# A change to a kernel

A Trainium2 kernel in Tile. Each change is traced through the code before it is run; then its result is given, and at the end why.

## The kernel

This version passes the check below. Parts that the changes do not touch are left out, as marked.

~~~python
from contextlib import ExitStack
import concourse.bass as bass
import concourse.tile as tile
from concourse import mybir
from concourse.masks import make_identity
from concourse._compat import with_exitstack
FP = mybir.dt.float32
AF = mybir.ActivationFunctionType
ALU = mybir.AluOpType
AX = mybir.AxisListType
P = 128
N = 64
D = 512
K = D // P
H = 8
TT = 2
T = TT * P
F = D // 2
EPS = 1e-5
@with_exitstack
def kernel_body(ctx: ExitStack, tc: tile.TileContext, a: dict, out: bass.AP):
    nc = tc.nc
    x_d, adj_d, adjT_d = a["x"], a["adj"], a["adjT"]
    n_tok = x_d.shape[0]
    n_blk = n_tok // T
    const = ctx.enter_context(tc.tile_pool(name="const", bufs=1))
    wpool = ctx.enter_context(tc.tile_pool(name="weights", bufs=1))
    big = ctx.enter_context(tc.tile_pool(name="big", bufs=2))
    med = ctx.enter_context(tc.tile_pool(name="med", bufs=3))
    snap = ctx.enter_context(tc.tile_pool(name="snap", bufs=2))
    small = ctx.enter_context(tc.tile_pool(name="small", bufs=3))
    ps_tr = ctx.enter_context(tc.tile_pool(name="ps_tr", bufs=2, space=bass.MemoryType.PSUM))
    ps_mm = ctx.enter_context(tc.tile_pool(name="ps_mm", bufs=4, space=bass.MemoryType.PSUM))
    ps_sc = ctx.enter_context(tc.tile_pool(name="ps_sc", bufs=2, space=bass.MemoryType.PSUM))
    def tokens(ap):
        return ap.rearrange("(t p) d -> p t d", p=P)
    def rows(b: int):
        return slice(b * T, (b + 1) * T)
    def load_x(b: int, source, stage: int):
        x = big.tile([P, TT, D], FP, tag="x", name=f"x{stage}_{b}", bufs=4)
        nc.sync.dma_start(x, tokens(source))
        return x
    def load_adjT(b: int, stage: int):
        adjT = med.tile([P, TT, N], FP, tag="adjT", name=f"adjT{stage}_{b}")
        nc.sync.dma_start(adjT, tokens(adjT_d[rows(b), :]))
        return adjT
    def load_adjq(b: int):
        adjq = med.tile([P, TT, 2, N], FP, tag="adjq", name=f"adjq_{b}")
        aq = adj_d[rows(b), :].rearrange("(t g q) j -> q t g j", g=2, q=N)
        for g in range(2):
            nc.sync.dma_start(adjq[g * N : (g + 1) * N], aq)
        return adjq
    B11, B21, B22, T1, T2, T4, T3 = range(7)
    quarters = ((B11, T3), (B21, B22))
    def slot(place: int, name: str):
        return wpool.tile([P, 7, 2, F], FP, tag=f"w{place}", name=name)
    def formed(w, engine):
        engine.tensor_tensor(w[:, T1], w[:, T3], w[:, B11], ALU.subtract)
        engine.tensor_tensor(w[:, T2], w[:, B22], w[:, T1], ALU.subtract)
        engine.tensor_tensor(w[:, T4], w[:, B21], w[:, T2], ALU.subtract)
        engine.tensor_tensor(w[:, T3], w[:, B22], w[:, T3], ALU.subtract)
    def fetched(name: str, place: int, queue):
        w = slot(place, name)
        for i in range(2):
            for j in range(2):
                queue.dma_start(
                    w[:, quarters[i][j]],
                    a[name][i * F : (i + 1) * F, j * F : (j + 1) * F].rearrange(
                        "(k p) o -> p k o", p=P
                    ),
                )
        return w
    def weight(name: str, place: int, queue):
        w = fetched(name, place, queue)
        formed(w, nc.gpsimd)
        return w
    def column(name: str):
        c = const.tile([P, K], FP, tag=name, name=name)
        nc.sync.dma_start(c, a[name])
        return c
    def row(name: str):
        r = const.tile([P, D], FP, tag=name, name=name)
        nc.sync.dma_start(r, a[name].to_broadcast([P, D]))
        return r
    def factor(ap, which: str, layer: int, queue):
        w = slot({"q": 4, "k": 5}[which], f"{which}_{layer}")
        w = w.rearrange("p s k o -> p (s k o)")[:, : K * D].rearrange("p (k o) -> p k o", k=K)
        for k in range(K):
            queue.dma_start(w[:, k, :], ap[k * P : (k + 1) * P, :])
        return w
    first = load_x(0, x_d[rows(0), :], 0), load_adjT(0, 0)
    f0 = [
        factor(a["L0_Wqk"][:, i * D : (i + 1) * D], c, 0, queue)
        for i, (c, queue) in enumerate((("q", nc.scalar), ("k", nc.sync)))
    ]
    w0v = fetched("L0_Wv", 1, nc.scalar)
    mcol = const.tile([P, n_tok // P], FP, tag="mcol", name="mcol")
    nc.sync.dma_start(mcol, a["maskcol"])
    b1q, b1k, b2q, b2k = (column(n) for n in ("L1_bq", "L1_bk", "L2_bq", "L2_bk"))
    b1v = row("L1_bv")
    ident = const.tile([P, P], FP, tag="ident", name="ident")
    make_identity(nc, ident)
    ones_bd = const.tile([P, P], FP, tag="ones_bd", name="ones_bd")
    nc.gpsimd.memset(ones_bd, 0.0)
    eye = const.tile([P, N], FP, tag="eye", name="eye")
    for g in range(2):
# ... lines 107 to 109 left out
    neghalf = const.tile([P, TT], FP, tag="neghalf", name="neghalf")
    nc.gpsimd.memset(neghalf, -0.5)
    def norm(x, name: str):
        stats = small.tile([P, TT, 6], FP, tag="stats", name=f"stats_{name}")
        mv = small.tile([P, TT, 2], FP, tag="mv", name=f"mv_{name}")
# ... lines 115 to 117 left out
        ve = small.tile([P, TT], FP, tag="ve", name=f"ve_{name}")
        nc.vector.tensor_scalar(ve, mv[:, :, 1], EPS, None, ALU.add)
        rstd = small.tile([P, TT], FP, tag="rstd", name=f"rstd_{name}")
        nc.gpsimd.tensor_tensor(rstd, ve, neghalf, ALU.pow)
        nmr = small.tile([P, TT], FP, tag="nmr", name=f"nmr_{name}")
        nc.vector.scalar_tensor_tensor(nmr, mv[:, :, 0], -1.0, rstd, ALU.mult, ALU.mult)
        hs = []
        for t in range(TT):
            h = med.tile([P, D], FP, tag="h", name=f"h_{name}_{t}", bufs=6)
# ... lines 127 to 131 left out
    def transposed(hs, name: str):
        hT = big.tile([P, K, T], FP, tag="hT", name=f"hT_{name}")
        for t, h in enumerate(hs):
            pt = ps_tr.tile([P, K, P], FP, tag="tr", name=f"tr_{name}_{t}")
            for k in range(K):
                nc.tensor.transpose(pt[:, k, :], h[:, k * P : (k + 1) * P], ident)
            ht = hT[:, :, t * P : (t + 1) * P]
            if t % 2:
                nc.scalar.copy(ht, pt)
            else:
                nc.vector.tensor_copy(ht, pt)
        return hT
    def norm_T(x, name: str):
        hs = norm(x, name)
        return hs, transposed(hs, name)
    def sums(hT, name: str, places=("S", "S")):
        A11, A12, A21, A22 = (
            hT[:, j * 2 : (j + 1) * 2, i * P : (i + 1) * P] for i in range(2) for j in range(2)
        )
        (S1, S2), (S3, S4) = (
            (s[:, 0], s[:, 1])
            for s in (
                med.tile([P, 2, 2, P], FP, tag=tag, name=f"S{i}_{name}", bufs=6 if tag == "S" else 3)
                for i, tag in enumerate(places)
            )
        )
        nc.gpsimd.tensor_tensor(S1, A21, A22, ALU.add)
        nc.gpsimd.tensor_tensor(S2, S1, A11, ALU.subtract)
        nc.gpsimd.tensor_tensor(S4, A12, S2, ALU.subtract)
        nc.gpsimd.tensor_tensor(S3, A11, A21, ALU.subtract)
        return {1: (A11, B11), 4: (A22, T4), 5: (S1, T1), 6: (S2, T2),
                2: (A12, B21), 3: (S4, B22), 7: (S3, T3)}
    class Product:
        def __init__(self, name: str, feature_major: bool = False):
            self.name, self.feature_major = name, feature_major
            ab = ps_mm.tile([P, 2, F], FP, tag="mm", name=f"ab_{name}")
            dc = ps_mm.tile([P, 2, F], FP, tag="mm", name=f"dc_{name}")
            self.a, self.b, self.d, self.c = ab[:, 0], ab[:, 1], dc[:, 0], dc[:, 1]
            self.begun = set()
        def add(self, which: int, ops, w, last: bool = True):
            dst, key = {
                1: (self.a, "a"), 2: (self.a, "a"), 6: (self.b, "a"), 7: (self.b, "a"),
                4: (self.d, "d"), 5: (self.c, "d"), 3: (self.c, "d"),
            }[which]
            left, place = ops[which]
            for k in range(2):
                if self.feature_major:
                    for m in range(2):
                        nc.tensor.matmul(
                            dst[:, m * P : (m + 1) * P],
                            w[:, place, k, m * P : (m + 1) * P], left[:, k, :],
                            start=key not in self.begun, stop=last and k == 1, skip_group_check=True,
                        )
                        self.begun.add(key)
                else:
                    nc.tensor.matmul(
                        dst, left[:, k, :], w[:, place, k, :],
                        start=key not in self.begun, stop=last and k == 1, skip_group_check=True,
                    )
                    self.begun.add(key)
        def early(self, ops, w, which, last: bool = True):
            for i in which:
                self.add(i, ops, w, last)
        def temp(self, tag):
            return snap.tile([P, F], FP, tag=tag, name=f"{tag}_{self.name}")
        def first(self, ops, w):
            self.early(ops, w, (1, 6))
            self.keep_ab()
        def second(self, ops, w, bias=None):
            self.early(ops, w, (5, 4))
            self.keep_dc(bias)
        def keep_ab(self):
            self.p1, self.u2 = self.temp("p1"), self.temp("u2")
            nc.scalar.copy(self.p1, self.a)
            nc.vector.tensor_tensor(self.u2, self.b, self.p1, ALU.add)
        def keep_dc(self, bias=None):
            self.p5, self.u3 = self.temp("p5"), self.temp("u3")
            if bias is None:
                nc.scalar.copy(self.p5, self.c)
            else:
                for m in range(2):
                    f = slice(m * P, (m + 1) * P)
                    nc.scalar.activation(
                        self.p5[:, f], self.c[:, f], AF.Identity, bias=bias[:, 2 + m : 3 + m]
                    )
        def late(self, ops, w, last: bool = True):
            for i in (2, 7, 3):
                self.add(i, ops, w, last)
        def store(self, y):
            nc.scalar.copy(y[:, 0, :F], self.a)
            nc.vector.tensor_tensor(self.u3, self.b, self.p1, ALU.add)
            nc.vector.tensor_tensor(y[:, 1, :F], self.d, self.u3, ALU.add)
            nc.vector.tensor_tensor(y[:, 0, F:], self.c, self.u2, ALU.add)
            nc.gpsimd.tensor_tensor(y[:, 1, F:], self.u3, self.p5, ALU.add)
        def store_T(self, y, bias):
            nc.vector.tensor_tensor(self.u3, self.b, self.p1, ALU.add)
            for m in range(2):
# ... lines 229 to 247 left out
            )
        def add_to(self, x):
            nc.gpsimd.tensor_tensor(x[:, 0, F:], self.u2, x[:, 0, F:], ALU.add)
            nc.gpsimd.tensor_tensor(x[:, 1, F:], self.p5, x[:, 1, F:], ALU.add)
            nc.vector.tensor_tensor(self.u3, self.b, self.p1, ALU.add)
            nc.gpsimd.tensor_tensor(x[:, 1, :F], self.u3, x[:, 1, :F], ALU.add)
            nc.vector.tensor_tensor(x[:, 0, F:], self.c, x[:, 0, F:], ALU.add)
            nc.vector.tensor_tensor(x[:, 0, :F], self.a, x[:, 0, :F], ALU.add)
            nc.vector.tensor_tensor(x[:, 1, :F], self.d, x[:, 1, :F], ALU.add)
            nc.gpsimd.tensor_tensor(x[:, 1, F:], self.u3, x[:, 1, F:], ALU.add)
    def side_by_side(*parts, between=()):
        between = iter(between)
        made = []
        for ops, w, bias, store, name in parts:
            p = Product(name, bias is not None)
            p.first(ops, w)
            if not made:
                for act in next(between, ()):
                    act()
            p.second(ops, w, bias)
            made.append(p)
        for p, (ops, w, bias, store, name) in zip(made, parts):
            for act in next(between, ()):
                act()
            p.late(ops, w)
            store(p)
        for acts in between:
            for act in acts:
                act()
    def products(uT, vT, name: str):
        ps = ps_sc.tile([P, TT, N], FP, tag="sc", name=f"sc_{name}")
        for t in range(TT):
            for k in range(K):
                for g in range(2):
                    c = slice(t * P + g * N, t * P + (g + 1) * N)
                    nc.tensor.matmul(
                        ps[g * N : (g + 1) * N, t, :], uT[:, k, c], vT[:, k, c],
                        start=(k == 0), stop=(k == K - 1), skip_group_check=True,
                    )
        return ps
    half = [slice(g * N, (g + 1) * N) for g in range(2)]
    def neighbour_sums(ps, e, us):
        for t in range(TT):
            for g in range(2):
                nc.tensor.matmul(
                    ps[t][half[g ^ t]], e[half[g], t, :], us[t][half[g]], start=True, stop=True
                )
        return [(0, slice(0, P), slice(0, P))] + [(1, half[g], half[1 - g]) for g in range(2)]
    def graph_sums(e, cols: int, name: str):
        ps = ps_sc.tile([P, cols], FP, tag="sc", name=f"sm_{name}")
        nc.tensor.matmul(ps, ones_bd, e, start=True, stop=True)
        return ps
    def reciprocals(e, name: str):
        den = graph_sums(e.rearrange("p t i -> p (t i)"), TT * N, name)
        r = small.tile([P, TT, N], FP, tag="r", name=f"r_{name}", bufs=2)
        nc.vector.reciprocal(r.rearrange("p t i -> p (t i)"), den)
        return r
    def transpose_weight(w, name: str):
        pts = [ps_mm.tile([P, K, P], FP, tag="mm", name=f"tw_{name}_{m}") for m in range(K)]
        for k in range(K):
            for m, pt in enumerate(pts):
                nc.tensor.transpose(pt[:, k, :], w[:, k, m * P : (m + 1) * P], ident)
        for m, pt in enumerate(pts):
            flat = pt.rearrange("p k i -> p (k i)")
            if m % 2:
                nc.scalar.copy(w[:, m, :], flat)
            else:
                nc.vector.tensor_copy(w[:, m, :], flat)
    def folded(aT, bT, layer: int, place: int):
        m = slot(place, f"fold{layer}")
        for i in range(K):
            pm = ps_mm.tile([P, D], FP, tag="mm", name=f"pf_{layer}_{i}")
            for k in range(K):
                nc.tensor.matmul(
                    pm, aT[:, k, i * P : (i + 1) * P], bT[:, k, :],
                    start=(k == 0), stop=(k == K - 1),
                )
            nc.scalar.copy(m[:, quarters[i // 2][0], i % 2, :], pm[:, :F])
            nc.vector.tensor_copy(m[:, quarters[i // 2][1], i % 2, :], pm[:, F:])
        return m
    def setup0():
        transpose_weight(f0[1], "k0")
        m = folded(*f0, 0, 0)
        formed(m, nc.vector)
        msc = const.tile([P, n_tok // P], FP, tag="msc", name="msc")
        nc.vector.tensor_scalar(msc, mcol, -(float(D) ** -0.5), None, ALU.mult)
        return m, msc
    def setup1():
        w1v = fetched("L1_Wv", 3, nc.sync)
        qT, kT = (factor(a[f"L1_W{c}"], c, 1, nc.sync) for c in "qk")
        for w, c in zip((qT, kT), "qk"):
            transpose_weight(w, f"{c}1")
        m = folded(kT, qT, 1, 2)
        formed(m, nc.gpsimd)
        pu = ps_sc.tile([P, K], FP, tag="sc", name="pu1")
        for i in range(K):
            for k in range(K):
                nc.tensor.matmul(
                    pu[:, i : i + 1], qT[:, k, i * P : (i + 1) * P], b1k[:, k : k + 1],
                    start=(k == 0), stop=(k == K - 1),
                )
        u = const.tile([P, K], FP, tag="u1", name="u1")
        nc.vector.tensor_copy(u, pu)
        bqr = med.tile([P, K, P], FP, tag="pT", name="bqr", bufs=3)
        nc.vector.tensor_copy(bqr, b1q.unsqueeze(2).to_broadcast([P, K, P]))
        pc = ps_mm.tile([P, D], FP, tag="mm", name="pc1")
        for k in range(K):
            nc.tensor.matmul(pc, bqr[:, k, :], kT[:, k, :], start=(k == 0), stop=(k == K - 1))
        c = const.tile([P, D], FP, tag="u30", name="c1")
        nc.scalar.copy(c, pc)
        pd = ps_sc.tile([P, 1], FP, tag="sc", name="pd1")
        for k in range(K):
            nc.tensor.matmul(
                pd, bqr[:, k, :], b1k[:, k : k + 1], start=(k == 0), stop=(k == K - 1)
            )
        d = const.tile([P, 1], FP, tag="d1", name="d1")
        nc.vector.tensor_copy(d, pd)
        formed(w1v, nc.gpsimd)
        return m, u, c, d, w1v, [weight(f"L2_W{c}", 4 + i, nc.sync) for i, c in enumerate("qk")]
    made1 = []
    def layer0_values(b: int, hT):
        ops = sums(hT, f"0_{b}")
        gv = big.tile([P, 2, TT, D], FP, tag="qk", name=f"gv_{b}")
        return ops, gv, (ops, w0v, None, lambda p: p.store(gv[:, 1]), f"v0_{b}")
    def layer0(b: int, x, adjT, hs, hT, between, ready=None):
        ops, gv, *part = ready or layer0_values(b, hT)
        am = small.tile([P, TT, N], FP, tag="am", name=f"am_{b}", bufs=2)
        nc.gpsimd.tensor_tensor(
            am,
            adjT,
            mcol[:, b * TT : (b + 1) * TT].unsqueeze(2).to_broadcast([P, TT, N]),
            ALU.mult,
        )
        pa = [ps_tr.tile([P, D], FP, tag="tr", name=f"pa_{b}_{t}") for t in range(TT)]
        aggs = [
            med.tile([P, D], FP, tag="agg", name=f"agg_{b}_{t}", bufs=2) for t in range(TT)
        ]
        for t, to, at in neighbour_sums(pa, am, hs):
            nc.scalar.copy(aggs[t][to], pa[t][at])
        side_by_side(
            (ops, m0, None, lambda p: p.store(gv[:, 0]), f"g0_{b}"), *part, between=between
        )
        w = small.tile([P, TT], FP, tag="w", name=f"w_{b}")
        for t in range(TT):
            nc.vector.scalar_tensor_tensor(
                aggs[t], gv[:, 0, t, :], msc[:, b * TT + t : b * TT + t + 1], aggs[t],
                ALU.mult, ALU.mult, accum_out=w[:, t : t + 1],
            )
        wd = small.tile([P, TT, N], FP, tag="e", name=f"wd_{b}")
        nc.vector.tensor_tensor(
            wd,
            eye.unsqueeze(1).to_broadcast([P, TT, N]),
            w.unsqueeze(2).to_broadcast([P, TT, N]),
            ALU.mult,
        )
        return x, gv, w, wd
    def layer0_end(b: int, x, gv, w, wd):
        wrow = graph_sums(wd.rearrange("p t i -> p (t i)"), TT * N, f"w_{b}")
        mn = small.tile([P, TT], FP, tag="mx0", name=f"mn0_{b}")
        nc.vector.tensor_reduce(
            mn, wrow.rearrange("p (t i) -> p t i", t=TT), AX.X, ALU.min
        )
        nc.vector.tensor_tensor(w, w, mn, ALU.subtract)
        tot = small.tile([P, TT], FP, tag="tot", name=f"tot_{b}")
        for t in range(TT):
            nc.scalar.activation(
                wd[:, t, :], wrow[:, t * N : (t + 1) * N], AF.Exp, bias=mn[:, t : t + 1],
                scale=-1.0, accum_out=tot[:, t : t + 1],
            )
        ex = small.tile([P, TT], FP, tag="ex", name=f"ex_{b}")
        nc.scalar.activation(ex, w, AF.Exp, scale=-1.0)
        att = small.tile([P, TT], FP, tag="att", name=f"att_{b}")
        nc.vector.reciprocal(att, tot)
        nc.vector.tensor_tensor(att, att, ex, ALU.mult)
        for t in range(TT):
            nc.vector.scalar_tensor_tensor(
                x[:, t, :], gv[:, 1, t, :], att[:, t : t + 1], x[:, t, :], ALU.mult, ALU.add
            )
    def layer1(b: int, x, adjT, hs, hT, between):
        if not made1:
            made1.extend(setup1())
        m1, u1, c1, d1, w1v = made1[:5]
        ops = sums(hT, f"1_{b}")
        gT = big.tile([P, K, T], FP, tag="qk", name=f"gT_{b}")
        v = big.tile([P, TT, D], FP, tag="v", name=f"v1_{b}")
        side_by_side(
            (ops, m1, u1, lambda p: p.store_T(gT, u1), f"g1_{b}"),
            (ops, w1v, None, lambda p: p.store(v), f"v1_{b}"),
            between=between,
        )
        be = small.tile([P, TT], FP, tag="be", name=f"be_{b}")
        for t in range(TT):
            hc = med.tile([P, D], FP, tag="agg", name=f"hc_{b}_{t}", bufs=2)
            nc.vector.scalar_tensor_tensor(
                hc, hs[t], 1.0, c1, ALU.mult, ALU.mult, accum_out=be[:, t : t + 1]
            )
        nc.vector.tensor_scalar(be, be, d1, None, ALU.add)
        s = products(gT, hT, f"1_{b}")
        e = small.tile([P, TT, N], FP, tag="e", name=f"e1_{b}")
        for t in range(TT):
            nc.scalar.activation(e[:, t, :], s[:, t, :], AF.Exp, bias=be[:, t : t + 1])
        nc.vector.tensor_tensor(e, e, adjT, ALU.mult)
        return v, e
    def layer1_end(b: int, x, v, e, to):
        po = [ps_sc.tile([P, D], FP, tag="sc", name=f"po1_{b}_{t}") for t in range(TT)]
        den = [ps_tr.tile([P, 1], FP, tag="tr", name=f"den1_{b}_{t}") for t in range(TT)]
        for t in range(TT):
            for g in range(2):
                nc.tensor.matmul(
                    den[t][half[g ^ t]], e[half[g], t, :], ones_bd[half[g], g * N : g * N + 1],
                    start=True, stop=True,
                )
        parts = neighbour_sums(po, e, [v[:, t, :] for t in range(TT)])
        r = small.tile([P, TT], FP, tag="r1", name=f"r1_{b}")
        for t in range(TT):
            nc.vector.reciprocal(r[:, t : t + 1], den[t])
        for t, out_at, at in parts:
            nc.vector.scalar_tensor_tensor(
                x[out_at, t, :], po[t][at], r[at, t : t + 1], x[out_at, t, :], ALU.mult, ALU.add
            )
        nc.sync.dma_start(tokens(to), x)
    hq = H // 2
    def setup2():
        bvc = const.tile([P, K], FP, tag="b2v", name="b2v")
        nc.sync.dma_start(bvc, a["L2_bv"].rearrange("o (k p) -> p (o k)", p=P))
        bo = const.tile([P, D], FP, tag="b2o", name="b2o")
        nc.sync.dma_start(bo, a["L2_bo"].to_broadcast([P, D]))
        wv, wo = fetched("L2_Wv", 0, nc.sync), fetched("L2_Wo", 1, nc.sync)
        yield bo, wv, wo
        formed(wv, nc.gpsimd)
        yield
        bvr = med.tile([P, K, P], FP, tag="pT", name="bvr2", bufs=3)
        nc.vector.tensor_copy(bvr, bvc.unsqueeze(2).to_broadcast([P, K, P]))
        pb = ps_mm.tile([P, 2, F], FP, tag="mm", name="pb2")
        for j in range(2):
            for k in range(K):
                nc.tensor.matmul(
                    pb[:, j, :], bvr[:, k, :], wo[:, quarters[k // 2][j], k % 2, :],
                    start=(k == 0), stop=(k == K - 1),
                )
        nc.vector.tensor_tensor(bo, pb.rearrange("p j f -> p (j f)"), bo, ALU.add)
        formed(wo, nc.gpsimd)
        yield
    def layer2_in(b: int, hT, between=()):
        ops = sums(hT, f"2_{b}")
        qk = big.tile([P, 2, K, T], FP, tag="qk", name=f"qk_{b}")
        side_by_side(*(
            (ops, w, bias, lambda p, i=i, bias=bias: p.store_T(qk[:, i], bias), f"{'qk'[i]}2_{b}")
            for i, (w, bias) in enumerate(zip(made1[5], (b2q, b2k)))
        ), between=between)
        return qk, ops
    def values(b: int, ops):
        p = Product(f"v2_{b}")
        p.first(ops, made2[1])
        p.second(ops, made2[1])
        yield
        p.late(ops, made2[1])
        v = big.tile([P, TT, D], FP, tag="v", name=f"v2_{b}")
        p.store(v)
        yield v
    def layer2_scores(b: int, adjq, qk):
        ss = [
            ps_sc.tile([P, TT, hq // 2, 2, N], FP, tag="sc", name=f"s2_{b}_{o}") for o in range(2)
        ]
        for t in range(TT):
            for c in range(hq):
                for g in range(2):
                    tok = slice(t * P + g * N, t * P + (g + 1) * N)
                    for par in range(2):
                        f = slice(par * N, (par + 1) * N)
                        half = par ^ (c % 2)
                        nc.tensor.matmul(
                            ss[c % 2][half * N : (half + 1) * N, t, c // 2, g, :],
                            qk[f, 0, c, tok], qk[f, 1, c, tok],
                            start=True, stop=True,
                        )
        es = []
        for o in range(2):
            e = med.tile([P, TT, hq // 2, 2, N], FP, tag="e2", name=f"e2_{b}_{o}", bufs=3)
            eh = e.rearrange("p t c g j -> p (t c g) j")
            nc.vector.tensor_tensor(
                e.rearrange("p t c g j -> p t c (g j)"),
                ss[o].rearrange("p t c g j -> p t c (g j)"),
                adjq.rearrange("p t g j -> p t (g j)")
                .unsqueeze(2)
                .to_broadcast([P, TT, hq // 2, 2 * N]),
                ALU.mult,
            )
            mx = small.tile([P, TT * hq], FP, tag="mx2", name=f"mx2_{b}_{o}")
            nc.vector.tensor_reduce(mx, eh, AX.X, ALU.max)
            nc.vector.tensor_tensor(
                eh, eh, mx.unsqueeze(2).to_broadcast([P, TT * hq, N]), ALU.subtract
            )
            nc.scalar.activation(e, e, AF.Exp, scale=0.25)
            r = small.tile([P, TT * hq], FP, tag="r2", name=f"r2_{b}_{o}")
            nc.vector.tensor_reduce(r, eh, AX.X, ALU.add)
            nc.vector.reciprocal(r, r)
            nc.gpsimd.tensor_tensor(
                eh, eh, r.unsqueeze(2).to_broadcast([P, TT * hq, N]), ALU.mult
            )
            es.append(e)
        return es
    def layer2_turned(b: int, es):
        pTs = []
        for o, e in enumerate(es):
            pt = ps_tr.tile([P, TT, hq // 2, P], FP, tag="tr", name=f"tr2_{b}_{o}")
            for t in range(TT):
                for c in range(hq // 2):
                    nc.tensor.transpose(
                        pt[:, t, c, :], e[:, t, c].rearrange("p g j -> p (g j)"), ident
                    )
            pT = med.tile([P, TT, hq // 2, P], FP, tag="pT", name=f"pT_{b}_{o}", bufs=3)
            nc.scalar.copy(pT, pt)
            pTs.append(pT)
        return pTs
    def layer2_context(b: int, v, pTs):
        pcs = [
            ps_sc.tile([P, hq, TT, N], FP, tag="sc", name=f"pc_{b}_{g}") for g in range(2)
        ]
        for o in range(2):
            for t in range(TT):
                for c in range(o, hq, 2):
                    for par in range(2):
                        f = (2 * c + par) * N
                        q = (par ^ o) * N
                        for g in range(2):
                            h = slice(g * N, (g + 1) * N)
                            nc.tensor.matmul(
                                pcs[g][par * N : (par + 1) * N, c, t, :],
                                v[h, t, f : f + N], pTs[o][h, t, c // 2, q : q + N],
                                start=True, stop=True,
                            )
        cT = big.tile([P, K, T], FP, tag="hT", name=f"cT_{b}")
        cg = cT.rearrange("p c (t g q) -> p c t g q", t=TT, g=2)
        for g in range(2):
            nc.scalar.copy(cg[:, :, :, g, :], pcs[g])
        return cT
    def out_part(b: int, x, cT):
        return sums(cT, f"c_{b}"), made2[2], None, lambda p: p.add_to(x), f"o2_{b}"
    def setup3():
        aw = const.tile([P, K, 2], FP, tag="aw", name="aw")
        nc.sync.dma_start(aw, a["L3_aw"])
        bv = const.tile([P, K], FP, tag="bv3", name="bv3")
        nc.sync.dma_start(bv, a["L3_bv"])
        ab = const.tile([P, 1], FP, tag="ab", name="ab")
        nc.sync.dma_start(ab, a["L3_ab"].to_broadcast([P, 1]))
        halves = []
        for i in range(2):
            w = big.tile([P, K // 2, D], FP, tag="v", name=f"w3vT_{i}")
            nc.sync.dma_start(
                w,
                a["L3_WvT"][i * D // 2 : (i + 1) * D // 2, :].rearrange("(k p) o -> p k o", p=P),
            )
            halves.append(w)
        us = []
        for s in range(2):
            awr = med.tile([P, K, P], FP, tag="pT", name=f"awr{s}", bufs=3)
            nc.vector.tensor_copy(awr, aw[:, :, s : s + 1].to_broadcast([P, K, P]))
            pu = ps_sc.tile([P, D], FP, tag="sc", name=f"pu{s}")
            for k in range(K):
                nc.tensor.matmul(
                    pu, awr[:, k, :], halves[k // 2][:, k % 2, :],
                    start=(k == 0), stop=(k == K - 1),
                )
            u = const.tile([P, D], FP, tag=f"u3{s}", name=f"u3{s}")
            nc.scalar.copy(u, pu)
            us.append(u)
        bvr = med.tile([P, K, P], FP, tag="pT", name="bvr", bufs=3)
        nc.vector.tensor_copy(bvr, bv.unsqueeze(2).to_broadcast([P, K, P]))
        pc = ps_sc.tile([P, 2], FP, tag="sc", name="pc3")
        for k in range(K):
            nc.tensor.matmul(pc, bvr[:, k, :], aw[:, k, :], start=(k == 0), stop=(k == K - 1))
        cc = small.tile([P, 2], FP, tag="cc", name="cc", bufs=1)
        nc.vector.tensor_copy(cc, pc)
        c3 = const.tile([P, 1], FP, tag="c3", name="c3")
        nc.vector.tensor_tensor(c3, cc[:, 0:1], cc[:, 1:2], ALU.add)
        nc.vector.tensor_tensor(c3, c3, ab, ALU.add)
        bs = const.tile([P, D], FP, tag="bs", name="bs")
        nc.sync.dma_start(bs, a["L3_bk"][0:1, :].to_broadcast([P, D]))
        for i in range(1, 3):
            bi = med.tile([P, D], FP, tag="agg", name=f"bk{i}", bufs=2)
            nc.sync.dma_start(bi, a["L3_bk"][i : i + 1, :].to_broadcast([P, D]))
            nc.gpsimd.tensor_tensor(bs, bs, bi, ALU.add)
        return us, c3, bs
    def layer3_norm(b: int, source):
        x = load_x(b, source, 3)
        adjT = load_adjT(b, 3)
        us, c3, _ = made3
        hs = norm(x, f"3_{b}")
        sij = small.tile([P, 2, TT], FP, tag="sij", name=f"sij_{b}")
        for s in range(2):
            for t in range(TT):
                hu = med.tile([P, D], FP, tag="agg", name=f"hu_{b}_{s}_{t}", bufs=2)
# ... lines 641 to 644 left out
        di = small.tile([P, TT, N], FP, tag="e", name=f"di_{b}")
# ... lines 646 to 651 left out
        sj = small.tile([P, TT], FP, tag="sj", name=f"sj_{b}")
        nc.vector.tensor_scalar(sj, sij[:, 0, :], c3, None, ALU.add)
        return x, adjT, hs, di, sj
    def layer3_in(b: int, x, adjT, hs, e, sj, made: list):
        pi = graph_sums(e.rearrange("p t i -> p (t i)"), TT * N, f"i_{b}")
        nc.vector.tensor_tensor(
            e,
            pi.rearrange("p (t i) -> p t i", t=TT),
            sj.unsqueeze(2).to_broadcast([P, TT, N]),
            ALU.add,
        )
        nc.vector.scalar_tensor_tensor(e, e, 0.2, e, ALU.mult, ALU.max)
        nc.scalar.activation(e, e, AF.Exp)
        al = small.tile([P, TT, N], FP, tag="am", name=f"al_{b}", bufs=2)
        nc.vector.tensor_tensor(al, e, adjT, ALU.mult)
        yield
        made.append((x, al, sums(transposed(hs, f"3_{b}"), f"3_{b}")))
        yield
    def layer3_head(b: int, ops, between):
        y = big.tile([P, 2, TT, D], FP, tag="qk", name=f"y12_{b}")
        side_by_side(*(
            (ops, w3[i], None, lambda p, i=i: p.store(y[:, i - 1]), f"y{i}_{b}") for i in (2, 1)
        ), between=between)
        return y
    def layer3_tail(b: int, al, ops, y):
# ... lines 677 to 679 left out
        den = [ps_tr.tile([P, 1], FP, tag="tr", name=f"den3_{b}_{t}") for t in range(TT)]
# ... lines 681 to 686 left out
        po = [ps_sc.tile([P, D], FP, tag="sc", name=f"po2_{b}_{t}") for t in range(TT)]
        parts = neighbour_sums(po, al, [y[:, 1, t, :] for t in range(TT)])
        r = small.tile([P, TT], FP, tag="r1", name=f"r3_{b}")
# ... lines 690 to 692 left out
        for t, to, at in parts:
# ... lines 694 to 697 left out
        y0 = big.tile([P, TT, D], FP, tag="v", name=f"y0_{b}")
# ... lines 699 to 709 left out
    def layer3_end(b: int, x, al, y, r, y0):
        po = [ps_sc.tile([P, D], FP, tag="sc", name=f"po3_{b}_{t}") for t in range(TT)]
        tz = [med.tile([P, D], FP, tag="pT", name=f"tz_{b}_{t}", bufs=3) for t in range(TT)]
        to, last = tokens(out[rows(b), :]), b + 1 == n_blk
        for t, out_at, at in neighbour_sums(po, al, [y[:, 0, t, :] for t in range(TT)]):
            nc.scalar.activation(tz[t][out_at], po[t][at], AF.Copy, scale=r[at, t : t + 1])
        for t in range(TT):
            nc.gpsimd.tensor_tensor(tz[t], tz[t], y0[:, t, :], ALU.add)
            nc.vector.scalar_tensor_tensor(
                x[:, t, :], tz[t], 0.0, x[:, t, :], ALU.max, ALU.add
            )
            if last:
                nc.sync.dma_start(to[:, t], x[:, t])
        if not last:
            nc.sync.dma_start(to, x)
    x1 = [tc.dram_tile([T, D], FP, name=f"x1_{b}") for b in range(n_blk)]
    x2 = [tc.dram_tile([T, D], FP, name=f"x2_{b}") for b in range(n_blk)]
    steps = [(layer, b0 + i) for b0 in range(0, n_blk, 2) for layer in (0, 1) for i in (0, 1)]
    loaded = {0: first}
    normed = {}
    def prepare(i: int):
        layer, b = steps[i]
        if b not in loaded:
            loaded[b] = load_x(b, x_d[rows(b), :], 0), load_adjT(b, 0)
        normed[i] = norm(loaded[b][0], f"{layer}_{b}")
    def turned(i: int):
        layer, b = steps[i]
        normed[i] = normed[i], transposed(normed[i], f"{layer}_{b}")
    loaded2, normed2 = {}, {}
    def prepare2(b: int):
        if b < n_blk:
            loaded2[b] = load_x(b, x1[b], 2), load_adjq(b)
            for t in range(TT):
                x = loaded2[b][0]
                nc.vector.tensor_tensor(x[:, t, :], x[:, t, :], b1v, ALU.add)
            normed2[b] = norm(x, f"2_{b}")
    def turned2(b: int):
        if b < n_blk:
            normed2[b] = transposed(normed2[b], f"2_{b}")
    prepare(0)
    transpose_weight(f0[0], "q0")
    formed(w0v, nc.vector)
    turned(0)
    *ready, part = layer0_values(0, normed[0][1])
    side_by_side(part)
    m0, msc = setup0()
    open_end = []
    for i, (layer, b) in enumerate(steps):
        between = [[], [], []]
        for n, end in open_end:
            between[n].append(end)
        if i + 1 < len(steps):
            between[0].append(lambda: prepare(i + 1))
            between[2].append(lambda: turned(i + 1))
        else:
            between[0].append(lambda: prepare2(0))
            between[2].append(lambda: turned2(0))
        if layer == 0:
            softmax = layer0(b, *loaded[b], *normed[i], between, ready)
            ready = None
            open_end = [(0, lambda b=b, softmax=softmax: layer0_end(b, *softmax))]
        else:
            attention = layer1(b, *loaded[b], *normed[i], between)
            open_end = [
                (1, lambda b=b, a=attention: layer1_end(b, loaded[b][0], *a, x1[b]))
            ]
        if i == len(steps) - 3:
            setup = setup2()
            made2 = next(setup)
    w3, made_in = {}, []
    made3 = normed3 = None
    ending = [lambda: None]
    def layer3_step(b: int, ahead: bool = True):
        x, al, ops = made_in.pop(0)
        stages = layer3_in(b + 1, *normed3, made_in) if b + 1 < n_blk else iter(())
        def begin():
            nonlocal normed3
            next(stages, None)
            if b + 2 < n_blk and ahead:
                normed3 = layer3_norm(b + 2, x2[b + 2])
        y = layer3_head(b, ops, [[begin], [ending.pop()], [lambda: next(stages, None)]])
        yield
        tail = layer3_tail(b, al, ops, y)
        next(tail)
        yield
        r_y0 = next(tail)
        ending.append(lambda: layer3_end(b, x, al, y, *r_y0))
        yield
    qk, ops = layer2_in(0, normed2[0], [[], [end for _, end in open_end]])
    next(setup)
    prepare2(1)
    *_, v = values(0, ops)
    next(setup)
    turned2(1)
    for i in (2, 1):
        w3[i] = weight(f"L3_Wk{i}", 1 + i, nc.sync)
    for b in range(n_blk):
        x, adjq = loaded2[b]
        es = layer2_scores(b, adjq, qk)
        for t in range(TT):
            nc.gpsimd.tensor_tensor(x[:, t, :], x[:, t, :], made2[0], ALU.add)
        stages = iter(())
        if b == n_blk - 2:
            stages = layer3_in(0, *normed3, made_in)
            next(stages)
        if b + 1 < n_blk:
            qk, ops = layer2_in(b + 1, normed2[b + 1])
        else:
            for _ in layer3_step(0, False):
                pass
        if b == n_blk - 2:
            w3[0] = weight("L3_Wk0", 4, nc.sync)
        pTs = layer2_turned(b, es)
        if b + 1 < n_blk:
            prepare2(b + 2)
            coming = values(b + 1, ops)
            next(coming)
        cT = layer2_context(b, v, pTs)
        part = out_part(b, x, cT)
        if b + 1 < n_blk:
            turned2(b + 2)
            v = next(coming)
        next(stages, None)
        side_by_side(part)
        nc.sync.dma_start(tokens(x2[b]), x)
        if b == n_blk - 4:
            made3 = setup3()
        if b >= n_blk - 3:
            normed3 = layer3_norm(b - n_blk + 3, x2[b - n_blk + 3])
    for b in range(1, n_blk):
        for _ in layer3_step(b):
            pass
    ending.pop()()
def _laid_out(i):
    def column(b):
        return b.reshape(K, P).T
    x = i["x"]
    g, n, d = x.shape
    return {
        "x": x.reshape(g * n, d),
        "adj": i["adj"].reshape(g * n, n),
        "adjT": i["adj"].transpose(0, 2, 1).reshape(g * n, n),
        "nodemask": i["nodemask"],
        "maskcol": i["nodemask"].reshape(g * n // P, P).T,
# ... lines 854 to 878 left out
def kernel(**inputs):
# ... lines 880 to 886 left out
    for name, v in _laid_out({k: _np.asarray(v) for k, v in inputs.items()}).items():
        v = _np.ascontiguousarray(v)
        arrays[f"in_{name}_dram"] = v
        args[name] = nc.dram_tensor(
# ... lines 891 to 893 left out
    out = nc.dram_tensor("out_0_dram", (shape[0] * shape[1], shape[2]), FP, kind="ExternalOutput").ap()
# ... lines 895 to 899 left out
~~~

## The check

Each version is built for the chip and then run in the instruction-level simulator with its race detector on. The run must end, and the outputs must be finite and agree with the reference within bounds. A version can fail by a data race, a semaphore race, a deadlock, NaN or inf, wrong values, a read of memory that it has not written, or a refusal by the build. The simulator fills memory that was never written with NaN and refuses most reads of bytes that still belong to an earlier tile. Tile gives a tile its slot at its first write; tiles of one tag take their slots in the order in which the code first writes them, while other ready work may be reordered; a deadlock over slots is found when the kernel is built.

## Change 1, to the kernel above

~~~diff
--- before.py
+++ after.py
@@ -54,11 +54,17 @@
     quarters = ((B11, T3), (B21, B22))
     def slot(place: int, name: str):
         return wpool.tile([P, 7, 2, F], FP, tag=f"w{place}", name=name)
+    sums_of_weights = ((T1, T3, B11), (T2, B22, T1), (T4, B21, T2), (T3, B22, T3))
     def formed(w, engine):
-        engine.tensor_tensor(w[:, T1], w[:, T3], w[:, B11], ALU.subtract)
-        engine.tensor_tensor(w[:, T2], w[:, B22], w[:, T1], ALU.subtract)
-        engine.tensor_tensor(w[:, T4], w[:, B21], w[:, T2], ALU.subtract)
-        engine.tensor_tensor(w[:, T3], w[:, B22], w[:, T3], ALU.subtract)
+        for to, x, y in sums_of_weights:
+            engine.tensor_tensor(w[:, to], w[:, x], w[:, y], ALU.subtract)
+    chores = []
+    def later(w):
+        chores.extend((w, s) for s in sums_of_weights)
+    def chore(n: int = 1):
+        for _ in range(min(n, len(chores))):
+            w, (to, x, y) = chores.pop(0)
+            nc.gpsimd.tensor_tensor(w[:, to], w[:, x], w[:, y], ALU.subtract)
     def fetched(name: str, place: int, queue):
         w = slot(place, name)
         for i in range(2):
@@ -93,7 +99,7 @@
         factor(a["L0_Wqk"][:, i * D : (i + 1) * D], c, 0, queue)
         for i, (c, queue) in enumerate((("q", nc.scalar), ("k", nc.sync)))
     ]
-    w0v = fetched("L0_Wv", 1, nc.scalar)
+    w0v = fetched("L0_Wv", 1, nc.sync)
     mcol = const.tile([P, n_tok // P], FP, tag="mcol", name="mcol")
     nc.sync.dma_start(mcol, a["maskcol"])
     b1q, b1k, b2q, b2k = (column(n) for n in ("L1_bq", "L1_bk", "L2_bq", "L2_bk"))
@@ -194,11 +200,14 @@
                 self.add(i, ops, w, last)
         def temp(self, tag):
             return snap.tile([P, F], FP, tag=tag, name=f"{tag}_{self.name}")
-        def first(self, ops, w):
-            self.early(ops, w, (1, 6))
-            self.keep_ab()
-        def second(self, ops, w, bias=None):
-            self.early(ops, w, (5, 4))
+        def first(self, ops, w, beside: bool = False):
+            self.early(ops, w, (1, 5) if beside else (1, 6))
+            if not beside:
+                self.keep_ab()
+        def second(self, ops, w, bias=None, beside: bool = False):
+            self.early(ops, w, (6, 4) if beside else (5, 4))
+            if beside:
+                self.keep_ab()
             self.keep_dc(bias)
         def keep_ab(self):
             self.p1, self.u2 = self.temp("p1"), self.temp("u2")
@@ -260,11 +269,11 @@
         made = []
         for ops, w, bias, store, name in parts:
             p = Product(name, bias is not None)
-            p.first(ops, w)
+            p.first(ops, w, len(parts) > 1)
             if not made:
                 for act in next(between, ()):
                     act()
-            p.second(ops, w, bias)
+            p.second(ops, w, bias, len(parts) > 1)
             made.append(p)
         for p, (ops, w, bias, store, name) in zip(made, parts):
             for act in next(between, ()):
@@ -326,15 +335,15 @@
             nc.vector.tensor_copy(m[:, quarters[i // 2][1], i % 2, :], pm[:, F:])
         return m
     def setup0():
-        transpose_weight(f0[1], "k0")
         m = folded(*f0, 0, 0)
         formed(m, nc.vector)
         msc = const.tile([P, n_tok // P], FP, tag="msc", name="msc")
         nc.vector.tensor_scalar(msc, mcol, -(float(D) ** -0.5), None, ALU.mult)
         return m, msc
     def setup1():
+        qT, kT = (factor(a[f"L1_W{c}"], c, 1, nc.sync) for c in "qk")
         w1v = fetched("L1_Wv", 3, nc.sync)
-        qT, kT = (factor(a[f"L1_W{c}"], c, 1, nc.sync) for c in "qk")
+        yield
         for w, c in zip((qT, kT), "qk"):
             transpose_weight(w, f"{c}1")
         m = folded(kT, qT, 1, 2)
@@ -363,14 +372,13 @@
         d = const.tile([P, 1], FP, tag="d1", name="d1")
         nc.vector.tensor_copy(d, pd)
         formed(w1v, nc.gpsimd)
-        return m, u, c, d, w1v, [weight(f"L2_W{c}", 4 + i, nc.sync) for i, c in enumerate("qk")]
-    made1 = []
-    def layer0_values(b: int, hT):
+        w2 = [fetched(f"L2_W{c}", 4 + i, nc.sync) for i, c in enumerate("qk")]
+        for w in w2:
+            later(w)
+        yield m, u, c, d, w1v, w2
+    def layer0(b: int, x, adjT, hs, hT, between):
         ops = sums(hT, f"0_{b}")
         gv = big.tile([P, 2, TT, D], FP, tag="qk", name=f"gv_{b}")
-        return ops, gv, (ops, w0v, None, lambda p: p.store(gv[:, 1]), f"v0_{b}")
-    def layer0(b: int, x, adjT, hs, hT, between, ready=None):
-        ops, gv, *part = ready or layer0_values(b, hT)
         am = small.tile([P, TT, N], FP, tag="am", name=f"am_{b}", bufs=2)
         nc.gpsimd.tensor_tensor(
             am,
@@ -384,9 +392,11 @@
         ]
         for t, to, at in neighbour_sums(pa, am, hs):
             nc.scalar.copy(aggs[t][to], pa[t][at])
-        side_by_side(
-            (ops, m0, None, lambda p: p.store(gv[:, 0]), f"g0_{b}"), *part, between=between
-        )
+        parts = [
+            (ops, m0, None, lambda p: p.store(gv[:, 0]), f"g0_{b}"),
+            (ops, w0v, None, lambda p: p.store(gv[:, 1]), f"v0_{b}"),
+        ]
+        side_by_side(*parts[:: 1 if b else -1], between=between)
         w = small.tile([P, TT], FP, tag="w", name=f"w_{b}")
         for t in range(TT):
             nc.vector.scalar_tensor_tensor(
@@ -424,8 +434,6 @@
                 x[:, t, :], gv[:, 1, t, :], att[:, t : t + 1], x[:, t, :], ALU.mult, ALU.add
             )
     def layer1(b: int, x, adjT, hs, hT, between):
-        if not made1:
-            made1.extend(setup1())
         m1, u1, c1, d1, w1v = made1[:5]
         ops = sums(hT, f"1_{b}")
         gT = big.tile([P, K, T], FP, tag="qk", name=f"gT_{b}")
@@ -470,24 +478,10 @@
     def setup2():
         bvc = const.tile([P, K], FP, tag="b2v", name="b2v")
         nc.sync.dma_start(bvc, a["L2_bv"].rearrange("o (k p) -> p (o k)", p=P))
-        bo = const.tile([P, D], FP, tag="b2o", name="b2o")
-        nc.sync.dma_start(bo, a["L2_bo"].to_broadcast([P, D]))
-        wv, wo = fetched("L2_Wv", 0, nc.sync), fetched("L2_Wo", 1, nc.sync)
-        yield bo, wv, wo
-        formed(wv, nc.gpsimd)
-        yield
-        bvr = med.tile([P, K, P], FP, tag="pT", name="bvr2", bufs=3)
-        nc.vector.tensor_copy(bvr, bvc.unsqueeze(2).to_broadcast([P, K, P]))
-        pb = ps_mm.tile([P, 2, F], FP, tag="mm", name="pb2")
-        for j in range(2):
-            for k in range(K):
-                nc.tensor.matmul(
-                    pb[:, j, :], bvr[:, k, :], wo[:, quarters[k // 2][j], k % 2, :],
-                    start=(k == 0), stop=(k == K - 1),
-                )
-        nc.vector.tensor_tensor(bo, pb.rearrange("p j f -> p (j f)"), bo, ALU.add)
-        formed(wo, nc.gpsimd)
-        yield
+        made = bvc, row("L2_bo"), fetched("L2_Wv", 0, nc.sync), fetched("L2_Wo", 1, nc.sync)
+        for w in made[2:]:
+            later(w)
+        return made
     def layer2_in(b: int, hT, between=()):
         ops = sums(hT, f"2_{b}")
         qk = big.tile([P, 2, K, T], FP, tag="qk", name=f"qk_{b}")
@@ -498,10 +492,10 @@
         return qk, ops
     def values(b: int, ops):
         p = Product(f"v2_{b}")
-        p.first(ops, made2[1])
-        p.second(ops, made2[1])
+        p.first(ops, made2[2])
+        p.second(ops, made2[2])
         yield
-        p.late(ops, made2[1])
+        p.late(ops, made2[2])
         v = big.tile([P, TT, D], FP, tag="v", name=f"v2_{b}")
         p.store(v)
         yield v
@@ -562,7 +556,7 @@
         return pTs
     def layer2_context(b: int, v, pTs):
         pcs = [
-            ps_sc.tile([P, hq, TT, N], FP, tag="sc", name=f"pc_{b}_{g}") for g in range(2)
+            ps_tr.tile([P, hq, TT, N], FP, tag="tr", name=f"pc_{b}_{g}") for g in range(2)
         ]
         for o in range(2):
             for t in range(TT):
@@ -579,11 +573,18 @@
                             )
         cT = big.tile([P, K, T], FP, tag="hT", name=f"cT_{b}")
         cg = cT.rearrange("p c (t g q) -> p c t g q", t=TT, g=2)
-        for g in range(2):
-            nc.scalar.copy(cg[:, :, :, g, :], pcs[g])
+        bvc = made2[0]
+        nc.vector.tensor_tensor(
+            cg[:, :, :, 0, :], pcs[0],
+            bvc.unsqueeze(2).unsqueeze(3).to_broadcast([P, K, TT, N]), ALU.add,
+        )
+        for c in range(K):
+            nc.scalar.activation(
+                cg[:, c, :, 1, :], pcs[1][:, c], AF.Identity, bias=bvc[:, c : c + 1]
+            )
         return cT
     def out_part(b: int, x, cT):
-        return sums(cT, f"c_{b}"), made2[2], None, lambda p: p.add_to(x), f"o2_{b}"
+        return sums(cT, f"c_{b}"), made2[3], None, lambda p: p.add_to(x), f"o2_{b}"
     def setup3():
         aw = const.tile([P, K, 2], FP, tag="aw", name="aw")
         nc.sync.dma_start(aw, a["L3_aw"])
@@ -748,14 +749,18 @@
             normed2[b] = transposed(normed2[b], f"2_{b}")
     prepare(0)
     transpose_weight(f0[0], "q0")
-    formed(w0v, nc.vector)
     turned(0)
-    *ready, part = layer0_values(0, normed[0][1])
-    side_by_side(part)
+    transpose_weight(f0[1], "k0")
     m0, msc = setup0()
+    formed(w0v, nc.gpsimd)
+    loaded[1] = load_x(1, x_d[rows(1), :], 0), load_adjT(1, 0)
+    setup = setup1()
+    next(setup)
     open_end = []
     for i, (layer, b) in enumerate(steps):
-        between = [[], [], []]
+        if i == 1:
+            made1 = next(setup)
+        between = [[], [lambda: chore(1 if i < len(steps) - 2 else 2)], []]
         for n, end in open_end:
             between[n].append(end)
         if i + 1 < len(steps):
@@ -765,8 +770,7 @@
             between[0].append(lambda: prepare2(0))
             between[2].append(lambda: turned2(0))
         if layer == 0:
-            softmax = layer0(b, *loaded[b], *normed[i], between, ready)
-            ready = None
+            softmax = layer0(b, *loaded[b], *normed[i], between)
             open_end = [(0, lambda b=b, softmax=softmax: layer0_end(b, *softmax))]
         else:
             attention = layer1(b, *loaded[b], *normed[i], between)
@@ -774,8 +778,7 @@
                 (1, lambda b=b, a=attention: layer1_end(b, loaded[b][0], *a, x1[b]))
             ]
         if i == len(steps) - 3:
-            setup = setup2()
-            made2 = next(setup)
+            made2 = setup2()
     w3, made_in = {}, []
     made3 = normed3 = None
     ending = [lambda: None]
@@ -796,18 +799,20 @@
         ending.append(lambda: layer3_end(b, x, al, y, *r_y0))
         yield
     qk, ops = layer2_in(0, normed2[0], [[], [end for _, end in open_end]])
-    next(setup)
     prepare2(1)
-    *_, v = values(0, ops)
-    next(setup)
+    coming = values(0, ops)
+    next(coming)
+    es = layer2_scores(0, loaded2[0][1], qk)
+    v = next(coming)
     turned2(1)
+    chore(4)
     for i in (2, 1):
-        w3[i] = weight(f"L3_Wk{i}", 1 + i, nc.sync)
+        w3[i] = fetched(f"L3_Wk{i}", 1 + i, nc.sync)
+        later(w3[i])
     for b in range(n_blk):
-        x, adjq = loaded2[b]
-        es = layer2_scores(b, adjq, qk)
-        for t in range(TT):
-            nc.gpsimd.tensor_tensor(x[:, t, :], x[:, t, :], made2[0], ALU.add)
+        x = loaded2[b][0]
+        for t in range(TT):
+            nc.gpsimd.tensor_tensor(x[:, t, :], x[:, t, :], made2[1], ALU.add)
         stages = iter(())
         if b == n_blk - 2:
             stages = layer3_in(0, *normed3, made_in)
@@ -815,22 +820,29 @@
         if b + 1 < n_blk:
             qk, ops = layer2_in(b + 1, normed2[b + 1])
         else:
-            for _ in layer3_step(0, False):
-                pass
+            parts = layer3_step(0, False)
+            next(parts)
         if b == n_blk - 2:
-            w3[0] = weight("L3_Wk0", 4, nc.sync)
+            w3[0] = fetched("L3_Wk0", 4, nc.sync)
+            later(w3[0])
         pTs = layer2_turned(b, es)
         if b + 1 < n_blk:
             prepare2(b + 2)
             coming = values(b + 1, ops)
             next(coming)
+            es = layer2_scores(b + 1, loaded2[b + 1][1], qk)
+        else:
+            next(parts)
         cT = layer2_context(b, v, pTs)
         part = out_part(b, x, cT)
         if b + 1 < n_blk:
+            v = next(coming)
             turned2(b + 2)
-            v = next(coming)
-        next(stages, None)
+            next(stages, None)
+        else:
+            next(parts)
         side_by_side(part)
+        chore(4 if b == n_blk - 2 else 1)
         nc.sync.dma_start(tokens(x2[b]), x)
         if b == n_blk - 4:
             made3 = setup3()
~~~

### Trace

1. The diff in order, without judgement.
- `formed` becomes a loop over `sums_of_weights`. `later` queues four subtractions per weight and `chore(n)` pops up to n onto gpsimd.
- The `w0v` DMA moves from the scalar queue to sync.
- `first`/`second` gain `beside`: products 1,5 then 6,4, with `keep_ab` later. PSUM tag `mm`, snap tags `p1,u2,p5,u3`.
- `setup0` loses the k transpose (now in the main code). `setup1` becomes a generator over slots w4, w5, w3.
- `layer0` builds both products itself, reversed for b=0.
- L2 q/k weights, L2 Wv/Wo and the L3 weights become `fetched` plus `later`.
- `setup2` returns `bvc, row, wv, wo`; indices into `made2` shift.
- `pcs` moves from `sc` to `tr`; the value bias is added at evacuation.
- Block 1 loads early. `layer2_scores` runs one block ahead. `layer3_step(0)` is spread over the last block.

2. `formed` and `chore` arithmetic. The tuples (T1,T3,B11), (T2,B22,T1), (T4,B21,T2), (T3,B22,T3) are the old four lines in order. T3 is overwritten last, after T1 has read it. Pops are FIFO, so the order within a weight holds.

3. `beside` and the written-bits. Product 1 starts bank `ab` (key "a") and 5 starts bank `dc` (key "d"). Product 6 has `start=False` into columns 256..511 of `ab`, where the bits were cleared, so it overwrites. Product 4 does likewise in `dc`. The Trainium skill's PSUM page states that a later group in disjoint columns finds its bits clear. In the feature-major form only the first m,k matmul of a key starts; the other m half finds clear bits.

4. Does `keep_ab` still see product 1 alone in `a`? 2 is added in `late`, after both halves. `p1` copies `a` after 1, `u2` reads `b` after 6, and `p5` reads `c` after 5 alone. Two products take 4 `mm` slots and 2 of each snap tag. The act in `between[0]` takes only norm work, `layer0_end` or graph sums (tag `sc`), never `mm` or snap.

5. Start-up slots. `f0` lies in w4 and w5, read by `folded(*f0,0,0)`. `transpose_weight(f0[1])` still precedes that call. `setup1`'s q/k DMAs into w4 and w5 follow all readers in the code; w1v in w3 has no earlier tenant. `x1`, `adjT1` keep their place in tag order (`prepare(1)` finds `b in loaded`). `w0v` is formed on gpsimd before `layer0(0)` reads it. Part order `v0, g0` changes only which half of `gv` is stored first; both are stored before `aggs` and `layer0_end` read them.

6. `made1`. At i=1 `next(setup)` yields a 6-tuple before any `layer1` (i=2). Its `sc`, `pT`, `mm` tiles are consumed inside the call, and no pending end holds PSUM there. `made1[5]` is the list of two weights.

7. Are L2 q/k formed in time? Eight chores enter at i=1, and `between[1]` pops one per step up to i=len-3. That is 2·n_blk−3 pops, so n_blk ≥ 6 suffices. `setup2` adds eight at the end of i=len-3. The last two steps pop 2+2, which is exactly `wv`. `values(0)` reads `made2[2]`, wv, fully formed. `chore(4)` then completes `wo` before the first `out_part`, which reads `made2[3]`.

8. Are the L3 weights formed in time? w3[2] and w3[1] add eight. Each b up to n_blk−3 pops one: n_blk−2 pops. At b=n_blk−2 w3[0] adds four and `chore(4)` pops four. Total before the last block: n_blk+2, against 12 needed for all three. The head needs the first eight, so n_blk ≥ 6. For `w3[0]` in the tail, n_blk ≥ 10. With 8 blocks its T4 would be never-written bytes and T3 a raw quarter; with 16 the queue drains, the first eight by b=7 and w3[0] at b=14. `n_tok` comes from inputs not printed, and the tail's product lines are left out. The `chore(4)` at n_blk−2 matches w3[0] exactly only if the earlier eight are gone, which points to the larger size, but no printed line proves it.

9. Bias algebra. `bvc` holds feature k·128+p. `pcs` partition par·64+d, column c is head 2c+par, feature c·128+par·64+d: they agree. Each attention row sums to 1 after `eh * r`, so adding the value bias to the context equals adding it to v. `x` gets `made2[1]`, the plain L2_bo row; the old `pb` fold is gone, so nothing is added twice.

10. Legality. `cg[:, :, :, 0, :]` is [P,4,2,64], as are `pcs[0]` and the broadcast `bvc`. VectorE has one PSUM tensor input. ScalarE takes `pcs[1][:, c]`, [P,2,64], with a [P,1] bias. Both write SBUF. Each 2 KiB `pcs` fills one bank in the two-slot `tr`, after `layer2_turned`'s `pt` tiles were copied to `pT`.

11. Scores one block ahead. `e2` has 3 slots: es(b) holds two, read by `layer2_turned(b)` before `layer2_scores(b+1)`. The fourth waits for a reader already in the code. `ss` takes both `sc` slots while `pcs` no longer needs them. `loaded2[b+1]` was set by an earlier `prepare2`. `v(b+1)` still follows `v(b)` in tag `v`.

12. `hT`, two slots. In block b: hT(b+1) live, cT(b) second, hT(b+2) third. `v = next(coming)` now precedes `turned2(b+2)`, so the release comes earlier than before.

13. Last block: the head's third between emits hT 3_1 beside hT 3_0. Then cT is the third and waits for the readers of hT 3_0. Might those include tail matmuls emitted after `layer2_context`? If the tail splits its product across its yields, yes. Those matmuls read hT 3_0, sums tiles and w3[0], none derived from cT, and their `mm` banks are already held. They are ready work that can go ahead, so no cycle closes on the printed lines. Tag `S` needs 3_0, 3_1 and c: six tiles, six slots. Tail `den3` precedes or follows `pcs` in `tr`; its readers do not need cT either.

14. Weighing. PSUM groups, slots, shapes and bias algebra hold. The riskiest new access is the deferred forming of weights: `wv` is closed by the 2+2 pops, w3[0] by `chore(4)` at n_blk−2 provided n_blk ≥ 10. With 8 blocks, the first failure would be a read of T4 never written. Second is the `hT` wait in the last block, closed by the independence of the tail matmuls. The expectation is a pass, with the unseen block count as the main doubt.

Verdict before the run: it passes the check (chance of passing: 64 in 100).

### Result

The version passed the check.

## Why change 1 passed

A near version read memory that it had not written, or went out of bounds:

~~~text
RuntimeError: Attempt to read data for sbuf tensor L2_Wv_9285 (id: 1747) accessed memory that's potentially conflicting with
  - fold0_270 (line 56, id: 29)
~~~

From that version to this one:

~~~diff
--- before.py
+++ after.py
@@ -761,6 +761,5 @@
         if i == 1:
             made1 = next(setup)
-        chore()
-        between = [[], [], []]
+        between = [[], [lambda: chore(1 if i < len(steps) - 2 else 2)], []]
         for n, end in open_end:
             between[n].append(end)
~~~

The place that could most easily break is the deferred forming of `L2_Wv`. `later` only queues four subtractions, and `values(0, ops)` soon reads the weight.

`setup2` queues eight chores at the end of step `len(steps) - 3`. Two steps remain. Here each runs `chore(2)` from `between[1]`, which `side_by_side` reaches in every two-part call. The pops are 2+2 = 4, so T1, T2, T4 and T3 all exist before the first read.

The near version ran one `chore()` at the top of each step. With the L2 q/k sums already drained, only T1 and T2 of `L2_Wv` were made. `values(0)` computes products 1, 6 and 5, then product 4, which reads `w[:, T4]`. The DMAs write only B11, T3, B21 and B22, so T4 still held the earlier tenant of tag `w0`, which `folded(*f0, 0, 0)` names `fold0`. The message names exactly these two tensors. It does not name the slice, but T4 is the only slice of `L2_Wv` that neither a DMA nor one of the two popped chores had written.

The deciding rule comes from the check and the message: most reads of bytes that still belong to an earlier tile are refused. Each slice of a new tile must be written before it is read.

On a chip. No chip run of this version is shown, and a pass in the simulator leaves that open.

The trace in hindsight. Step 7 decided it: 2·n_blk−3 single pops, then 2+2, "which is exactly `wv`". The recount agrees, and so does the n_blk ≥ 6 bound. One detail of steps 8 and 14 is false: with too few pops, T4 of `w3[0]` would not be never-written bytes. Tag `w4` had earlier tenants, such as `L2_Wq`, so the read would be refused as bytes of an earlier tile, as in the message above. The counts do not depend on it. Step 8's n_blk ≥ 10 also recounts: n_blk+2 pops before the last block against 12 needed. The pass makes a block count below that unlikely, though the count stays unprinted and the tail's product lines are left out. Step 13 rested partly on a guess about `layer3_tail`; the pass settles that the build finds no slot cycle there.

To carry over. When the forming of a tile's slices is moved into a queue drained a few items at a time, count the pops between queueing and the first read of each slice, including the last steps before the consumer.
